# A change to a kernel

A Trainium2 kernel in raw Bass. Each change is traced through the code before it is run; then its result is given, and at the end why.

## The kernel

This version passes the check below. Parts that the changes do not touch are left out, as marked.

~~~python
from contextlib import ExitStack
import numpy as np
import concourse.bass as bass
from concourse import mybir
F32 = mybir.dt.float32
F32R = mybir.dt.float32r
BF16 = mybir.dt.bfloat16
ALU = mybir.AluOpType
ACT = mybir.ActivationFunctionType
AX = mybir.AxisListType
P = 128
B = 16
T = 2
L = T * P
NH = 16
HD = P // NH
G = 4
ROWS = P // G
MAX_HI = 3 * HD
MAX_LO = MAX_HI + 1
LAT = 32
NE = 8
EPS = 1e-5
MASKED = -1e30
class Event:
    def __init__(self, sem, per, base):
        self.sem, self.per, self.base = sem, per, base
    def at(self, seq, n=None):
        return seq * self.per + (self.base + (self.per if n is None else n))
# ... lines 30 to 42 left out
        act.wait_ge(e["xt_ps"].sem, count)
    act.copy(c.xin[:, par], c.X[:, s]).then_inc(e["xin"].sem, 1)
class Core:
# ... lines 46 to 48 left out
        sb = self.sb
        self.made = self.sem("constants_made")
        self.X = sb("X", [P, B, T, P])
        self.ident = sb("ident", [P, P])
        self.ident_r = sb("ident_r", [P, P], F32R)
        self.ident_b = sb("ident_b", [P, P], BF16)
        self.mask_f = sb("mask_f", [P, 2, P])
# ... lines 56 to 62 left out
        self.A = ctx.enter_context(nc.psum_tensor("A", [P, 2, 512], F32))
        self.S = ctx.enter_context(nc.psum_tensor("S", [P, 2, 2, 512], F32))
        self.O = ctx.enter_context(nc.psum_tensor("O", [P, 2, 512], F32))
        self.xin = sb("xin", [P, 2, T, P])
        self.xT = sb("xT", [P, L])
        self.xres = sb("xres", [P, T, P])
        self.res = sb("res", [P, T, P])
        self.stats = sb("stats", [P, T, 6])
        self.mv = sb("mv", [P, T, 2])
        self.ve = sb("ve", [P, T])
        self.rstd = sb("rstd", [P, T])
        self.trig = sb("trig", [P, 2, 2, L])
        self.t12 = sb("t12", [P, 2, 2, L])
        self.rot = sb("rot", [P, 2, L])
        self.hi = sb("hi", [P, 2, L], F32R)
        self.lo = sb("lo", [P, 2, L], F32R)
        self.QS = sb("QS", [P, 2, G, L], F32R)
        self.KS = sb("KS", [P, 2, G, L], F32R)
# ... lines 81 to 85 left out
        self.OT = sb("OT", [P, G, L])
        self.rinv = sb("rinv", [P, T, G, G])
        self.ctx_sb = sb("ctx_sb", [P, T, P])
        self.ctxT = sb("ctxT", [P, L])
    def sb(self, name, shape, dt=F32):
        return self.ctx.enter_context(self.nc.sbuf_tensor(name, shape, dt))
    def sem(self, name):
        return self.ctx.enter_context(self.nc.semaphore(name))
    def events(self, **per):
        for k in per:
            if k not in self.signals:
                self.signals[k] = [self.sem(k), 0]
        out = {k: Event(*[self.signals[k][0], v, self.signals[k][1]]) for k, v in per.items()}
        for k, v in per.items():
            self.signals[k][1] += v * B
        return out
LN_EVENTS = dict(res=1, bn=2, mv=2, ve=1, rstd=1, x=2)
# ... lines 103 to 105 left out
            dve.wait_ge(e["res"].sem, e["res"].at(s))
        dve.bn_stats(c.stats[:, t, :], c.res[:, t, :]).then_inc(e["bn"].sem, 1)
# ... lines 108 to 110 left out
        dve.wait_ge(e["bn"].sem, count)
        dve.bn_aggr(c.mv[:, t, :], c.stats[:, t, :]).then_inc(e["mv"].sem, 1)
# ... lines 113 to 115 left out
    pool.wait_ge(e["mv"].sem, count)
    pool.tensor_tensor(c.ve[:], c.mv[:, :, 1], c.eps[:], ALU.add).then_inc(e["ve"].sem, 1)
    count = held(pool, e["ve"].at(s))
    pool.wait_ge(c.made, 1)
    pool.wait_ge(e["ve"].sem, count)
    pool.tensor_tensor(c.rstd[:], c.ve[:], c.minus_half[:], ALU.pow).then_inc(e["rstd"].sem, 1)
def norm_write(c, e, dve, s):
    dve.wait_ge(e["rstd"].sem, e["rstd"].at(s))
# ... lines 124 to 127 left out
    def __init__(self, c, name, kind, layer, w):
        self.c, self.kind, self.layer, self.w = c, kind, layer, w
        ev = dict(xin=1, xt_ps=1, xt=1, v_ps=1, v=T, hi=1, lo=1, qst_ps=1, qs=1, kst_ps=1, ks=1,
                  p2=6, probs=6, pv=2, ot=2, ctx_ps=1, ctx=2, out_ps=1, xres=1, **LN_EVENTS)
        if kind == "sigmoid":
            ev.update(rot=2, add=1)
        else:
            ev.update(proj_ps=2, t12=4, rot=1, p1=6, rmax=6, mhi=1, m=1, mx_ps=2, qm=2,
                      rinv=2, ctxt_ps=1, ctxt=1)
        if kind == "latent":
            ev.update(lat_ps=1, lbn=T, lmv=T, lve=1, lrstd=1, lnorm=T, lscale=T, lat=T, latt_ps=1, latt=1)
        self.e = c.events(**ev)
        self.rest = None
        self.v_bank = c.O[:, 0] if kind == "latent" else c.A[:, 1]
        self.scale = HD ** -0.5 if kind != "sigmoid" else 2 * HD ** -0.5
# ... lines 143 to 148 left out
                pool.wait_ge(e["xt_ps"].sem, count)
# ... lines 150 to 154 left out
            pool.tensor_copy(c.xin[:, par], c.X[:, s]).then_inc(e["xin"].sem, 1)
# ... lines 156 to 159 left out
                pool.wait_ge(e["res"].sem, count)
# ... lines 161 to 163 left out
                pool.tensor_copy(c.xres[:], c.X[:, s]).then_inc(e["xres"].sem, 1)
# ... lines 165 to 189 left out
        c, e, w, kind = self.c, self.e, self.w, self.kind
        soft = kind != "sigmoid"
        def x_transposes(s, par):
            pe.wait_ge(e["xin"].sem, e["xin"].at(s))
# ... lines 194 to 197 left out
            mm.then_inc(e["xt_ps"].sem, 1)
        def latent(s, par):
            pe.wait_ge(e["xt"].sem, e["xt"].at(s))
# ... lines 201 to 212 left out
            pe.wait_ge(e["xt"].sem, e["xt"].at(s))
# ... lines 214 to 232 left out
                pe.wait_ge(e["xt"].sem, e["xt"].at(s))
# ... lines 234 to 244 left out
                pe.wait_ge(e["hi"].sem, e["hi"].at(s))
                pe.wait_ge(e["lo"].sem, e["lo"].at(s))
                if soft:
                    pe.wait_ge(e["t12"].sem, e["t12"].at(s))
                else:
                    pe.wait_ge(e["xt"].sem, e["xt"].at(s))
# ... lines 251 to 321 left out
        def weighted(s, par, pr, has_front=True):
# ... lines 323 to 333 left out
                    pe.wait_ge(e["res"].sem, e["res"].at(s - 1))
# ... lines 335 to 345 left out
        def out_transposes(s, has_front, last=False):
# ... lines 347 to 350 left out
                    pe.wait_ge(e["xt"].sem, e["xt"].at(s + 2))
# ... lines 352 to 364 left out
        def output(s, par, last=False):
# ... lines 366 to 500 left out
        c, e, w, kind = self.c, self.e, self.w, self.kind
        soft = kind != "sigmoid"
        def x_copy(s):
            act.wait_ge(e["xt_ps"].sem, e["xt_ps"].at(s))
# ... lines 505 to 509 left out
                    act.wait_ge(e["rot"].sem, e["rot"].at(s - 1))
            act.copy(c.xT[:], c.A[:, 0, 0:L]).then_inc(e["xt"].sem, 1)
# ... lines 512 to 517 left out
            act.wait_ge(e["rot"].sem, e["rot"].at(s))
            if begun(s - 1):
                act.wait_ge(e["kst_ps"].sem, e["kst_ps"].at(s - 1))
            act.copy(c.hi[:], c.rot[:]).then_inc(e["hi"].sem, 1)
# ... lines 522 to 605 left out
        c, e, w, kind = self.c, self.e, self.w, self.kind
# ... lines 607 to 631 left out
                dve.wait_ge(e["xin"].sem, e["xin"].at(s))
# ... lines 633 to 652 left out
                    dve.wait_ge(e["rot"].sem, e["rot"].at(s - 1))
# ... lines 654 to 658 left out
                                                 ALU.add, ALU.mult).then_inc(e["t12"].sem, 1)
                dve.wait_ge(e["t12"].sem, e["t12"].at(s))
                if begun(s - 1):
                    dve.wait_ge(e["lo"].sem, e["lo"].at(s - 1))
                if begun(s - 1):
                    dve.wait_ge(e["hi"].sem, e["hi"].at(s - 1))
                dve.tensor_tensor(c.rot[:], c.t12[:, 0], c.t12[:, 1], ALU.add).then_inc(e["rot"].sem, 1)
            else:
                dve.wait_ge(e["xt"].sem, e["xt"].at(s))
                if begun(s - 1):
                    dve.wait_ge(e["lo"].sem, e["lo"].at(s - 1))
                if begun(s - 1):
                    dve.wait_ge(e["hi"].sem, e["hi"].at(s - 1))
                for j in range(2):
                    dve.tensor_scalar(c.rot[:, j, :], c.xT[:], w["sqk"][:, j:j + 1], None,
                                      ALU.mult).then_inc(e["rot"].sem, 1)
        def round_lo(s):
            dve.wait_ge(e["hi"].sem, e["hi"].at(s))
# ... lines 677 to 679 left out
                dve.wait_ge(e["rot"].sem, e["rot"].at(s))
            dve.tensor_tensor(c.lo[:], c.rot[:], c.hi[:].bitcast(F32), ALU.subtract).then_inc(e["lo"].sem, 1)
# ... lines 682 to 734 left out
                    dve.wait_ge(e["add"].sem, e["add"].at(s - 1))
# ... lines 736 to 746 left out
            dve.wait_ge(e["xres"].sem, e["xres"].at(s))
# ... lines 748 to 751 left out
                dve.tensor_tensor(c.res[:], out, c.xres[:], ALU.add).then_inc(e["res"].sem, 1)
# ... lines 753 to 755 left out
                   .then_inc(e["add"].sem, 1)
                dve.wait_ge(e["add"].sem, e["add"].at(s))
                dve.tensor_tensor(c.res[:], c.ctxT[:].rearrange("p (t d) -> p t d", t=T), c.xres[:], ALU.add)\
                   .then_inc(e["res"].sem, 1)
# ... lines 760 to 832 left out
    def __init__(self, c, name, w):
        self.c, self.w = c, w
        self.e = c.events(zero=1, xin=1, xt_ps=1, xt=1, mixed=2, xk=1, xr=1, k_ps=1, relu=1, act=1,
                          r_ps=1, v_ps=1, gate=1, gated=1, xres=1, **LN_EVENTS)
# ... lines 837 to 840 left out
    def pool(self, pool):
        c, e = self.c, self.e
        def tail(s, par):
            if begun(s - 1):
                count = held(pool, e["res"].at(s - 1))
                pool.wait_ge(c.made, 1)
                pool.wait_ge(e["res"].sem, count)
            pool.tensor_copy(c.xres[:], c.X[:, s]).then_inc(e["xres"].sem, 1)
            norm_rstd(c, e, pool, s)
        def step(k, par, has_tail, has_front):
            if has_tail:
                tail(k - 1, 1 - par)
        pipeline(pool, lambda s, par: None, step, tail)
# ... lines 854 to 856 left out
            pe.wait_ge(e["xin"].sem, e["xin"].at(s))
            if begun(s - 2):
                pe.wait_ge(e["xt"].sem, e["xt"].at(s - 2))
# ... lines 860 to 969 left out
    def __init__(self, c, name, w):
        self.c, self.w = c, w
        self.e = c.events(xin=1, xt_ps=1, xt=1, q_ps=1, q=1, kv_ps=1, kv=T, g_ps=1, g=1,
                          o_ps=1, o=1, out_ps=1, xres=1, **LN_EVENTS)
    banks = ChannelMix.banks
    def pool(self, pool):
        c, e, w = self.c, self.e, self.w
        def tail(s, par):
            if begun(s - 1):
                count = held(pool, e["res"].at(s - 1))
                pool.wait_ge(c.made, 1)
                pool.wait_ge(e["res"].sem, count)
            pool.tensor_tensor(c.xres[:], c.X[:, s], w["bo"][:].unsqueeze(1).broadcast_to((P, T, P)), ALU.add).then_inc(e["xres"].sem, 1)
            norm_rstd(c, e, pool, s)
        def step(k, par, has_tail, has_front):
            if has_tail:
                tail(k - 1, 1 - par)
        pipeline(pool, lambda s, par: None, step, tail)
# ... lines 988 to 1020 left out
        def output(s, par):
            b = self.banks(par)
            pe.wait_ge(e["o"].sem, e["o"].at(s))
            for t in range(T):
                mm = pe.matmul(b[2][:, t * P:(t + 1) * P], w["oT"][:, t * P:(t + 1) * P], w["wo"][:], start=True, stop=True)
            mm.then_inc(e["out_ps"].sem, 1)
# ... lines 1027 to 1108 left out
class Mlp:
    def __init__(self, c, name, w, out):
        self.c, self.w, self.out = c, w, out
        self.e = c.events(xin=1, xt_ps=1, xt=1, h_ps=2, ha=2, hd=2, y_ps=1, xres=1, stored=16, **LN_EVENTS)
    banks = ChannelMix.banks
    def pool(self, pool):
        c, e, w = self.c, self.e, self.w
        def tail(s, par):
            if begun(s - 1):
                count = held(pool, e["res"].at(s - 1))
                pool.wait_ge(c.made, 1)
                pool.wait_ge(e["res"].sem, count)
            pool.tensor_tensor(c.xres[:], c.X[:, s], w["b2"][:].unsqueeze(1).broadcast_to((P, T, P)), ALU.add).then_inc(e["xres"].sem, 1)
            norm_rstd(c, e, pool, s)
        def step(k, par, has_tail, has_front):
            if has_tail:
                tail(k - 1, 1 - par)
        pipeline(pool, lambda s, par: None, step, tail)
    def sync(self, sp):
        c, e = self.c, self.e
        with sp.Fori(0, B) as s:
            sp.wait_ge(e["x"].sem, e["x"].at(s))
            sp.dma_start(self.out[s].rearrange("(t p) d -> p t d", t=T), c.X[:, s]).then_inc(e["stored"].sem, 16)
        sp.wait_ge(e["stored"].sem, e["stored"].at(B - 1))
# ... lines 1133 to 1172 left out
    def act(self, act):
# ... lines 1174 to 1182 left out
        def middle(s, par):
# ... lines 1184 to 1186 left out
            for j in range(2):
                act.activation(w["h"][:, par, j], self.banks(par)[2][:, j * L:(j + 1) * L], ACT.Relu,
                               bias=w["b1"][:, j:j + 1]).then_inc(e["ha"].sem, 1)
# ... lines 1190 to 1224 left out
class Experts:
    def __init__(self, c, name, layer, w):
# ... lines 1227 to 1231 left out
        self.e = c.events(xin=1, xt_ps=1, xt=1, lg_ps=1, d=1, ex=1, gate=self.NG, sc=1, z=T, z_ps=1, zT=1,
                          wt_ps=1, wt=1, b_ps=1, acc0=1, zhi=1, zlo=1, h_ps=NE, ha=NE * self.NA, hd=NE * self.ND,
                          y_ps=NE, acc=NE - 1, xres=1, **LN_EVENTS)
        c, hidden = self.c, w["hidden"]
# ... lines 1236 to 1282 left out
    def pe(self, pe):
        c, e, w, NJ = self.c, self.e, self.w, self.NJ
# ... lines 1285 to 1317 left out
        def hidden(s, par, x):
# ... lines 1319 to 1332 left out
            for j in range(NJ):
                bank, col = self.place(j)
                out, chunk = c.S[:, x % 2, bank, col:col + L], slice(j * P, (j + 1) * P)
# ... lines 1336 to 1339 left out
        def output(s, x):
            pe.wait_ge(e["ha"].sem, e["ha"].at(s, (x + 1) * self.NA))
            if self.ND:
                pe.wait_ge(e["hd"].sem, e["hd"].at(s, (x + 1) * self.ND))
            if x >= 2:
                pe.wait_ge(e["acc"].sem, e["acc"].at(s, x - 1))
            else:
                added = e["acc"] if x == 0 else e["res"]
                if begun(s - 1):
                    pe.wait_ge(added.sem, added.at(s - 1))
            for t in range(T):
                for j in range(NJ):
                    mm = pe.matmul(c.O[:, x % 2, t * P:(t + 1) * P], w["h"][:, x % 2, j, t * P:(t + 1) * P],
                                   w["w2"][:, x * NJ + j], start=j == 0, stop=j == NJ - 1)
            mm.then_inc(e["y_ps"].sem, 1)
# ... lines 1355 to 1370 left out
    def act(self, act):
# ... lines 1372 to 1401 left out
        def relu(s, x):
            act.wait_ge(e["h_ps"].sem, e["h_ps"].at(s, x + 1))
            if x >= 2:
                act.wait_ge(e["y_ps"].sem, e["y_ps"].at(s, x - 1))
            else:
                if begun(s - 1):
                    act.wait_ge(e["y_ps"].sem, e["y_ps"].at(s - 1, NE + x - 1))
            for j in range(self.NA):
                bank, col = self.place(j)
                act.activation(w["h"][:, x % 2, j], c.S[:, x % 2, bank, col:col + L], ACT.Relu,
                               bias=w["b1"][:, x * self.NJ + j:x * self.NJ + j + 1]).then_inc(e["ha"].sem, 1)
# ... lines 1413 to 1421 left out
    def dve(self, dve):
        c, e, w, NJ = self.c, self.e, self.w, self.NJ
        def bc(col):
            return col.unsqueeze(2).broadcast_to((P, T, NE))
        def gate(s, par, part):
            n = (0, 2, 5, 9, 13, 17)[part]
            def link(ins):
                nonlocal n
                n += 1
                ins.then_inc(e["gate"].sem, 1)
                count = held(dve, e["gate"].at(s, n))
                dve.wait_ge(c.made, 1)
                dve.wait_ge(e["gate"].sem, count)
            if part == 0:
                dve.wait_ge(e["lg_ps"].sem, e["lg_ps"].at(s))
                lg = c.A[:, 1, 0:T * NE].rearrange("p (t x) -> p t x", x=NE)
# ... lines 1438 to 1458 left out
        def blend_one(s, par, part, link):
            v1, v2, i1, i2 = picks()
# ... lines 1461 to 1480 left out
        def blend_two(s, par, part, link):
            v1, v2, i1, i2 = picks()
            iota = w["iota"][:].unsqueeze(1).broadcast_to((P, T, NE))
# ... lines 1484 to 1493 left out
            else:
                sc_free(s)
                dve.tensor_tensor(w["sc"][:, par], w["oh"][:, 4], bc(w["g"][:, 1]), ALU.mult).then_inc(e["sc"].sem, 1)
        def sc_free(s):
            if begun(s - 2):
                dve.wait_ge(e["wt_ps"].sem, e["wt_ps"].at(s - 2))
            if begun(s - 2):
                dve.wait_ge(e["res"].sem, e["res"].at(s - 2))
        def start_sum(s):
            dve.wait_ge(e["b_ps"].sem, e["b_ps"].at(s))
            dve.wait_ge(e["xres"].sem, e["xres"].at(s))
            dve.tensor_tensor(w["acc0"][:].rearrange("p t d -> p (t d)"), c.A[:, 1, 0:L],
                              c.xres[:].rearrange("p t d -> p (t d)"), ALU.add).then_inc(e["acc0"].sem, 1)
        def relu(s, x):
            dve.wait_ge(e["h_ps"].sem, e["h_ps"].at(s, x + 1))
            if x >= 2:
                dve.wait_ge(e["y_ps"].sem, e["y_ps"].at(s, x - 1))
            else:
                if begun(s - 1):
                    dve.wait_ge(e["y_ps"].sem, e["y_ps"].at(s - 1, NE + x - 1))
            for j in range(self.NA, NJ):
                bank, col = self.place(j)
                dve.tensor_scalar(w["h"][:, x % 2, j], c.S[:, x % 2, bank, col:col + L], w["b1"][:, x * NJ + j:x * NJ + j + 1],
                                  0.0, ALU.add, ALU.max).then_inc(e["hd"].sem, 1)
        def add(s, par, x):
            dve.wait_ge(e["y_ps"].sem, e["y_ps"].at(s, x + 1))
# ... lines 1520 to 1529 left out
            for t in range(T):
                ins = dve.scalar_tensor_tensor(dst[:, t, :], c.O[:, x % 2, t * P:(t + 1) * P], w["sc"][:, par, t, x:x + 1],
                                               src[:, t, :], ALU.mult, ALU.add)
            ins.then_inc((e["res"] if x == NE - 1 else e["acc"]).sem, 1)
        def low(s, par):
            dve.wait_ge(e["zhi"].sem, e["zhi"].at(s))
            if begun(s - 2):
                dve.wait_ge(e["h_ps"].sem, e["h_ps"].at(s - 2))
# ... lines 1538 to 1544 left out
        def step(k, par, has_tail, has_front):
            for x in range(NE):
# ... lines 1547 to 1550 left out
                if x > 0:
                    add(k, par, x - 1)
                if has_front and x == 6:
                    gate(k + 1, 1 - par, 5)
                if has_front and x == 7:
                    low(k + 1, 1 - par)
                if x == 1 and has_tail:
                    norm_write(c, e, dve, k - 1)
            add(k, par, NE - 1)
            norm_stats(c, e, dve, k)
# ... lines 1561 to 1566 stand in the diff
        sb = c.sb
        loads = {n: [] for n in ("consts", "l0", "x0", "x", "moe0", "l1", "l2", "moe2", "l3")}
        def load(group, dst, src):
            loads[group].append((dst, src))
            return dst
        def row(name):
            return d[name].rearrange("(o n) -> o n", o=1).broadcast_to((P, d[name].shape[0]))
        raw_spread = c.probs[:, 0:2].rearrange("p n b g l -> p (n b g l)")[:, 0:4 * G * P]
        load("consts", c.ident[:], d["ident"])
# ... lines 1576 to 1582 left out
        def carve(shapes, at=0):
            got = {}
            for name, shape in shapes.items():
                size = int(np.prod(shape))
                axes = " ".join("abc"[:len(shape)])
                view = work[:, at:at + size]
                got[name] = view.rearrange(f"p ({axes}) -> p {axes}", **dict(zip("abc", shape)))
                at += size
            assert at <= 6 * 2 * G * P
            return got
        w0 = dict(wqk_both=sb("wqk0", [P, 2, 2, P]), wv=sb("wv0", [P, P]), wo=sb("wo0", [P, P]),
# ... lines 1594 to 1599 left out
        w1 = dict(wq=sb("wq1", [P, 2, P]), uk=sb("uk1", [LAT, 2, P]), uv=sb("uv1", [LAT, P]),
# ... lines 1601 to 1616 left out
        w2 = dict(raw_qk=sb("raw_qk", [P, 2]), raw_v=sb("raw_v", [P, P]), sqk=sb("sqk", [P, 2]),
# ... lines 1618 to 1620 left out
        moe = {}
        for layer, hidden in ((0, d["w1_0"].shape[2]), (2, d["w1_2"].shape[2])):
            nj = hidden // P
            moe[layer] = m = dict(
                hidden=hidden, w1=sb(f"ew1_{layer}", [P, NE, hidden]), w2=sb(f"ew2_{layer}", [P, NE * nj, P]),
                b1=sb(f"eb1_{layer}", [P, NE * nj]), b2=sb(f"eb2_{layer}", [NE, P]), gate=sb(f"eg_{layer}", [P, NE]),
                bg=sb(f"ebg_{layer}", [P, NE]))
            load(f"moe{layer}", m["w1"][:], d[f"w1_{layer}"])
            load(f"moe{layer}", m["w2"][:], d[f"w2_{layer}"])
            load(f"moe{layer}", m["b1"][:], d[f"b1_{layer}"])
# ... lines 1631 to 1637 stand in the diff
                      top=sb("top", [P, T]), total=sb("total", [P, T]), inv=sb("inv", [P, T]), g=sb("g", [P, 8, T]),
                      wT=sb("wT", [NE, L]))
        for m in moe.values():
# ... lines 1641 to 1646 stand in the diff
        for dst, name in ((w3["wq"], "wq3"), (w3["wkv"], "wkv3"), (w3["wo"], "wo3"), (w3["bq"], "bq3"), (w3["blocks"], "blocks")):
            load("l3", dst[:], d[name])
        load("l3", w3["bkv"][:], row("bkv3"))
        load("l3", w3["bo"][:], row("bo3"))
        w4 = dict(w1=sb("w1_3", [P, 4 * P]), w2=sb("w2_3", [P, 4, P]), b1=sb("b1_3", [P, 4]), b2=sb("b2_3", [P, P]),
                             xT=w3["xT"], h=shared["h"])
        for dst, name in ((w4["w1"], "w1_3"), (w4["w2"], "w2_3"), (w4["b1"], "b1_3")):
            load("l3", dst[:], d[name])
        load("l3", w4["b2"][:], row("b2_3"))
# ... lines 1656 to 1666 stand in the diff
            eng.wait_ge(loaded[group], 16 * len(loads[group]))
            if n == 0:
                eng.wait_ge(loaded["x0"], 16 * len(loads["x0"]))
                eng.wait_ge(loaded["consts"], 16 * len(loads["consts"]))
                eng.wait_ge(made, N_MADE)
            else:
                eng.wait_ge(phases[n - 1][1].e["x"].sem, phases[n - 1][1].e["x"].at(done))
            return phase
        block = ctx.enter_context(nc.Block())
        @block.sync
        def _(sp):
# ... lines 1678 to 1688 stand in the diff
                enter(pe, n).pe(pe)
# ... lines 1690 to 1696 stand in the diff
        @block.vector
        def _(dve):
            dve.memset(c.V[:], 0.0).then_inc(made, 1)
            dve.memset(c.M[:].bitcast(F32), 0.0).then_inc(made, 1)
            dve.memset(c.ones[:], 1.0).then_inc(made, 1)
            dve.memset(c.eps[:], EPS).then_inc(made, 1)
            dve.memset(c.minus_half[:], -0.5).then_inc(made, 1)
            dve.memset(w1["bqk"][:], 0.0).then_inc(made, 1)
# ... lines 1705 to 1718 stand in the diff
                    dve.tensor_scalar(wm["nu"][:], wm["mu"][:], -1.0, 1.0, ALU.mult, ALU.add).then_inc(signs, 1)
                    dve.wait_ge(loaded["l2"], 16 * len(loads["l2"]))
                    dve.tensor_scalar(w2["neg_qk"][:], w2["raw_qk"][:], 0.0, None, ALU.is_lt).then_inc(signs, 1)
                    dve.tensor_scalar(w2["neg_v"][:], w2["raw_v"][:], 0.0, 0.5, ALU.is_lt, ALU.mult).then_inc(signs, 1)
                    dve.tensor_scalar(w2["sv"][:], w2["raw_v"][:], 0.0, 0.5, ALU.is_gt, ALU.mult).then_inc(signs, 1)
                    dve.wait_ge(signs, 4)
                    dve.scalar_tensor_tensor(w2["sqk"][:], w2["raw_qk"][:], 0.0, w2["neg_qk"][:], ALU.is_gt, ALU.subtract)\
                       .then_inc(signs, 1)
                    dve.tensor_tensor(w2["sv"][:], w2["sv"][:], w2["neg_v"][:], ALU.subtract).then_inc(signs, 1)
                    dve.wait_ge(signs, 6)
                phase.dve(dve)
def shape_constants():
    f = np.float32
    rows = np.arange(P)
# ... lines 1733 to 1743 left out
    half = HD // 2
# ... lines 1745 to 1757 left out
def layout(inputs):
# ... lines 1759 to 1776 left out
    for layer, pre, names in ((0, "L0_ffn_", ("gate_w", "w1", "b1", "w2", "b2")), (2, "L2_ffn_", ("Wg", "W1", "b1", "W2", "b2"))):
        gate, w1, b1, w2, b2 = (a[pre + n] for n in names)
# ... lines 1779 to 1803 left out
~~~

## The check

Each version is built for the chip and then run in the instruction-level simulator with its race detector on. The run must end, and the outputs must be finite and agree with the reference within bounds. A version can fail by a data race, a semaphore race, a deadlock, NaN or inf, wrong values, a read of memory that it has not written, or a refusal by the build. The simulator fills memory that was never written with NaN and refuses most reads of bytes that still belong to an earlier tile.

## Change 1, to the kernel above

~~~diff
--- before.py
+++ after.py
@@ -1561,6 +1561,329 @@
             if has_front:
                 start_sum(k + 1)
         pipeline(dve, front, step, lambda s, par: norm_write(c, e, dve, s))
+class Routed:
+    SLOTS = 256
+    def __init__(self, c, name, layer, w):
+        self.c, self.layer, self.w = c, layer, w
+        self.K = 1 if layer == 0 else 2
+        self.hidden = w["hidden"]
+        self.NJ = self.hidden // P
+        self.NA = self.NJ // 2
+        self.NT = (self.K * B * L + NE * (self.SLOTS - 1)) // self.SLOTS
+        self.e = c.events(**{"res": 1, "bn": 2, "mv": 2, "ve": 1, "rstd": 1, "nmr": 1, "x": 2})
+        names = ("xt_ps", "xt", "lg", "gate", "ex", "rank_ps", "za", "zd", "scat", "tx_ps", "hi", "lo", "whi", "wlo",
+                 "w2c", "h_ps", "ha", "hd", "y_ps", "yg", "in0", "in1", "out0", "out1", "got0", "got1", "got2", "got3")
+        self.s = {n: c.sem(f"{name}_{n}") for n in names}
+        nc = c.nc
+        self.rows = nc.dram_tensor(f"{name}_rows", [self.NT * self.SLOTS, P], F32, kind="Internal").ap()
+        self.made = nc.dram_tensor(f"{name}_made", [self.NT * self.SLOTS, P], F32, kind="Internal").ap()
+        self.LOGITS, self.WEIGHT, self.CHOSEN, self.SLOT, self.TILES = 3, 26, 24, 41, 44
+    def pool(self, pool):
+        c, s, w, e = self.c, self.s, self.w, self.e
+        n2 = self.NJ * P
+        def fetch(j):
+            par = j % 2
+            x = pool.value_load(w["te"][0:1, j:j + 1], min_val=0, max_val=NE - 1)
+            if j >= 2:
+                pool.wait_ge(s["y_ps"], j - 1)
+                pool.wait_ge(s["ha"], (j - 1) * self.NA)
+                pool.wait_ge(s["hd"], (j - 1) * self.NA)
+                pool.wait_ge(s["yg"], j - 1)
+            pool.tensor_copy(w["b1c"][:, par, 0:self.NJ], w["b1x"][:, x, :]).then_inc(s["w2c"], 1)
+            pool.tensor_copy(w["w2c"][:, par, 0:n2], w["w2x"][:, x, :]).then_inc(s["w2c"], 1)
+            pool.tensor_copy(w["b2c"][:, par], w["b2x"][:, x, :]).then_inc(s["w2c"], 1)
+        pool.wait_ge(s["gate"], self.SLOT)
+        for n in range(B * T):
+            q, t = n // T, n % T
+            if q < w["z_act"]:
+                pool.wait_ge(s["za"], n + 1)
+            else:
+                pool.wait_ge(s["zd"], q - w["z_act"] + 1)
+            pool.indirect_dma_start(self.rows, bass.IndirectOffsetOnAxis(w["sli"][:, n:n + 1], 0), w["z"][:, q, t, :],
+                                    None).then_inc(s["scat"], 16)
+        pool.wait_ge(s["gate"], self.TILES)
+        for j in range(self.NT):
+            fetch(j)
+        pool.wait_ge(s["out0"], 16 * ((self.NT + 1) // 2))
+        pool.wait_ge(s["out1"], 16 * (self.NT // 2))
+        def gather(q):
+            if q >= 4:
+                pool.wait_ge(e["res"].sem, e["res"].at(q - 4))
+            for t in range(T):
+                pool.indirect_dma_start(w["yt"][:, q % 4, t, :], None, self.made,
+                                        bass.IndirectOffsetOnAxis(w["sli"][:, 2 * q + t:2 * q + t + 1], 0))\
+                    .then_inc(s[f"got{q % 4}"], 16)
+        def scales(g):
+            at = slice(8 * g, 8 * g + 8)
+            pool.wait_ge(e["mv"].sem, e["mv"].at(4 * g + 3))
+            pool.tensor_tensor(w["ves"][:, at], w["mvs"][:, at, 1], w["epss"][:], ALU.add).then_inc(e["ve"].sem, 2)
+            pool.tensor_tensor(w["minus"][:, at], w["zeros"][:, 0:8], w["mvs"][:, at, 0], ALU.subtract).then_inc(e["ve"].sem, 2)
+            pool.wait_ge(e["ve"].sem, e["ve"].at(4 * g + 3))
+            pool.tensor_tensor(w["rstds"][:, at], w["ves"][:, at], w["halves"][:], ALU.pow).then_inc(e["rstd"].sem, 4)
+            pool.wait_ge(e["rstd"].sem, e["rstd"].at(4 * g + 3))
+            pool.tensor_tensor(w["nmr"][:, at], w["minus"][:, at], w["rstds"][:, at], ALU.mult).then_inc(e["nmr"].sem, 4)
+        for q in range(4):
+            gather(q)
+        for g in range(4):
+            for q in range(4 * g + 4, min(4 * g + 8, B)):
+                gather(q)
+            scales(g)
+    def sync(self, sp):
+        s, w = self.s, self.w
+        def load(j):
+            if j >= 2:
+                sp.wait_ge(s["tx_ps"], j - 1)
+            sp.dma_start(self.c.xin[:, j % 2], self.rows[j * self.SLOTS:(j + 1) * self.SLOTS].rearrange("(t p) d -> p t d", t=T))\
+              .then_inc(s[f"in{j % 2}"], 16)
+        def store(j):
+            sp.wait_ge(s["yg"], j + 1)
+            sp.dma_start(self.made[j * self.SLOTS:(j + 1) * self.SLOTS].rearrange("(t p) d -> p t d", t=T), w["yg"][j % 2])\
+              .then_inc(s[f"out{j % 2}"], 16)
+        sp.wait_ge(s["scat"], 16 * B * T)
+        for j in range(self.NT):
+            load(j)
+            if j >= 2:
+                store(j - 2)
+        store(self.NT - 2)
+        store(self.NT - 1)
+    def pe(self, pe):
+        c, s, w, NJ, NA = self.c, self.s, self.w, self.NJ, self.NA
+        def transposes(q):
+            if q >= 2:
+                pe.wait_ge(s["xt"], q - 1)
+            for t in range(T):
+                mm = pe.transpose(c.S[:, q % 2, 0, t * P:(t + 1) * P], c.X[:, q, t, :], c.ident[:])
+            mm.then_inc(s["xt_ps"], 1)
+        def logits(q):
+            pe.wait_ge(s["xt"], q + 1)
+            for t in range(T):
+                n = 2 * q + t
+                mm = pe.matmul(c.A[:, 1, n * NE:(n + 1) * NE], c.rot[:, q % 2, t * P:(t + 1) * P], w["gate"][:],
+                               start=True, stop=True)
+            mm.then_inc(s["lg"], 1)
+        for q in range(B):
+            transposes(q)
+            if q > 0:
+                logits(q - 1)
+        logits(B - 1)
+        pe.wait_ge(s["gate"], self.CHOSEN)
+        pe.matmul(c.O[:, 0, 0:B * T * NE], w["earlier"][:], w["ohb"][:], start=True, stop=True)
+        pe.matmul(c.O[:, 1, 0:B * T * NE], w["ones_b"][:], w["ohb"][:], start=True, stop=True).then_inc(s["rank_ps"], 1)
+        def tile_transposes(j):
+            pe.wait_ge(s[f"in{j % 2}"], 16 * (j // 2 + 1))
+            if j >= 2:
+                pe.wait_ge(s["hi"], j - 1)
+                pe.wait_ge(s["lo"], j - 1)
+            for t in range(T):
+                mm = pe.transpose(c.A[:, j % 2, t * P:(t + 1) * P], c.xin[:, j % 2, t, :], c.ident[:])
+            mm.then_inc(s["tx_ps"], 1)
+        def hidden(j):
+            par = j % 2
+            pe.wait_ge(s["lo"], j + 1)
+            pe.wait_ge(s["wlo"], j + 1)
+            if j >= 2:
+                pe.wait_ge(s["ha"], (j - 1) * NA)
+                pe.wait_ge(s["hd"], (j - 1) * NA)
+            for n in range(NJ):
+                half, col = n // NA, (n % NA) * L
+                out, chunk = c.S[:, par, half, col:col + L], slice(n * P, (n + 1) * P)
+                pe.matmul(out, w["whi"][par][:, chunk], c.hi[:, par], start=True, stop=False)
+                pe.matmul(out, w["whi"][par][:, chunk], c.lo[:, par], start=False, stop=False)
+                mm = pe.matmul(out, w["wlo"][par][:, chunk], c.hi[:, par], start=False, stop=True)
+                if n % NA == NA - 1:
+                    mm.then_inc(s["h_ps"], 1)
+        def output(j):
+            par = j % 2
+            pe.wait_ge(s["ha"], (j + 1) * NA)
+            pe.wait_ge(s["hd"], (j + 1) * NA)
+            pe.wait_ge(s["w2c"], 3 * j + 3)
+            if j >= 2:
+                pe.wait_ge(s["yg"], j - 1)
+            for t in range(T):
+                for n in range(NJ):
+                    mm = pe.matmul(c.O[:, par, t * P:(t + 1) * P], w["h"][:, par, n, t * P:(t + 1) * P],
+                                   w["w2c"][:, par, n * P:(n + 1) * P], start=n == 0, stop=n == NJ - 1)
+            mm.then_inc(s["y_ps"], 1)
+        tile_transposes(0)
+        for j in range(self.NT):
+            hidden(j)
+            if j + 1 < self.NT:
+                tile_transposes(j + 1)
+            if j > 0:
+                output(j - 1)
+        output(self.NT - 1)
+    def act(self, act):
+        c, s, w, e, NJ, NA = self.c, self.s, self.w, self.e, self.NJ, self.NA
+        for q in range(B):
+            act.wait_ge(s["xt_ps"], q + 1)
+            if q >= 2:
+                act.wait_ge(s["lg"], q - 1)
+            act.copy(c.rot[:, q % 2], c.S[:, q % 2, 0, 0:L]).then_inc(s["xt"], 1)
+        act.wait_ge(s["gate"], self.LOGITS)
+        act.activation(w["EX"], w["LG"], ACT.Exp).then_inc(s["ex"], 1)
+        if self.layer == 0:
+            act.wait_ge(s["gate"], self.WEIGHT)
+            for n in range(2 * w["z_act"]):
+                act.activation(w["z"][:, n // T, n % T, :], c.X[:, n // T, n % T, :], ACT.Copy, scale=w["wt"][:, n:n + 1])\
+                   .then_inc(s["za"], 1)
+        def weights_hi(j):
+            x = act.value_load(w["te"][0:1, j:j + 1], min_val=0, max_val=NE - 1)
+            if j >= 2:
+                act.wait_ge(s["h_ps"], 2 * (j - 1))
+                act.wait_ge(s["wlo"], j - 1)
+            act.copy(w["whi"][j % 2], w["w1"][:, x, :]).then_inc(s["whi"], 1)
+        def rows_hi(j):
+            act.wait_ge(s["tx_ps"], j + 1)
+            if j >= 2:
+                act.wait_ge(s["h_ps"], 2 * (j - 1))
+                act.wait_ge(s["lo"], j - 1)
+            act.copy(c.hi[:, j % 2], c.A[:, j % 2, 0:L]).then_inc(s["hi"], 1)
+        def relu(j):
+            par = j % 2
+            act.wait_ge(s["h_ps"], 2 * j + 1)
+            act.wait_ge(s["w2c"], 3 * j + 1)
+            if j >= 2:
+                act.wait_ge(s["y_ps"], j - 1)
+            for n in range(NA):
+                act.activation(w["h"][:, par, n], c.S[:, par, 0, n * L:(n + 1) * L], ACT.Relu, bias=w["b1c"][:, par, n:n + 1])\
+                   .then_inc(s["ha"], 1)
+        act.wait_ge(s["gate"], self.TILES)
+        weights_hi(0)
+        rows_hi(0)
+        for j in range(self.NT):
+            if j + 1 < self.NT:
+                weights_hi(j + 1)
+                rows_hi(j + 1)
+            relu(j)
+        for q in range(B):
+            act.wait_ge(e["nmr"].sem, e["nmr"].at(q))
+            for t in range(T):
+                n = 2 * q + t
+                act.activation(c.X[:, q, t, :], c.X[:, q, t, :], ACT.Identity, bias=w["nmr"][:, n:n + 1],
+                               scale=w["rstds"][:, n:n + 1]).then_inc(e["x"].sem, 1)
+    def dve(self, dve):
+        c, s, w, e, NJ, NA = self.c, self.s, self.w, self.e, self.NJ, self.NA
+        N = B * T
+        n = 0
+        def link(ins):
+            nonlocal n
+            n += 1
+            ins.then_inc(s["gate"], 1)
+            dve.wait_ge(s["gate"], n)
+        def by_token(col):
+            return col.unsqueeze(2).broadcast_to((P, N, NE))
+        def by_expert(r):
+            return r.unsqueeze(1).broadcast_to((P, N, NE))
+        LG, EX, PR, T1, OH1, OH2, C = (w[k][:, :, :] for k in ("LG", "EX", "PR", "T1", "OH1", "OH2", "C"))
+        tok = w["tok"]
+        mx, total, inv, v1, m1, v2, m2, last = (tok[:, k] for k in range(8))
+        dve.wait_ge(s["lg"], B)
+        link(dve.tensor_tensor(LG, c.A[:, 1, 0:N * NE].rearrange("p (j x) -> p j x", x=NE), by_expert(w["bg"][:]), ALU.add))
+        link(dve.tensor_reduce(mx, LG, AX.X, ALU.max, negate=True))
+        link(dve.tensor_tensor(LG, LG, by_token(mx), ALU.add))
+        dve.wait_ge(s["ex"], 1)
+        link(dve.tensor_reduce(total, EX, AX.X, ALU.add))
+        link(dve.reciprocal(inv, total))
+        link(dve.tensor_tensor(PR, EX, by_token(inv), ALU.mult))
+        link(dve.tensor_reduce(v1, PR, AX.X, ALU.max))
+        link(dve.tensor_tensor(T1, PR, by_token(v1), ALU.is_equal))
+        link(dve.tensor_tensor(T1, T1, by_expert(w["down"][:]), ALU.mult))
+        link(dve.tensor_reduce(m1, T1, AX.X, ALU.max))
+        link(dve.tensor_tensor(OH1, by_expert(w["down"][:]), by_token(m1), ALU.is_equal))
+        link(dve.scalar_tensor_tensor(C, OH1, -2.0, PR, ALU.mult, ALU.add))
+        link(dve.tensor_reduce(v2, C, AX.X, ALU.max))
+        link(dve.tensor_tensor(T1, C, by_token(v2), ALU.is_equal))
+        link(dve.tensor_tensor(T1, T1, by_expert(w["down"][:]), ALU.mult))
+        link(dve.tensor_reduce(m2, T1, AX.X, ALU.max))
+        link(dve.tensor_tensor(OH2, by_expert(w["down"][:]), by_token(m2), ALU.is_equal))
+        link(dve.tensor_tensor(T1, OH1, OH2, ALU.add))
+        link(dve.tensor_tensor(C, T1, PR, ALU.mult))
+        link(dve.scalar_tensor_tensor(T1, C, 0.0, by_expert(w["up"][:]), ALU.is_gt, ALU.mult))
+        link(dve.tensor_reduce(last, T1, AX.X, ALU.max))
+        link(dve.tensor_tensor(OH1, by_expert(w["up"][:]), by_token(last), ALU.is_equal))
+        link(dve.tensor_tensor(T1, C, OH1, ALU.mult))
+        link(dve.tensor_copy(w["ohb"][:].rearrange("p (j x) -> p j x", x=NE), OH1))
+        assert n == self.CHOSEN
+        link(dve.tensor_reduce(w["wt"][:], T1, AX.X, ALU.add))
+        link(dve.memset(tok[:, 0], 0.0))
+        assert n == self.WEIGHT
+        counts, full, ends, starts, shift = (w["per"][:, k] for k in range(5))
+        totals, upto = w["totals"], w["upto"]
+        dve.wait_ge(s["rank_ps"], 1)
+        link(dve.tensor_copy(totals.rearrange("p (x j) -> p x j", x=NE), c.O[:, 1, 0:N * NE].rearrange("p (j x) -> p x j", x=NE)))
+        link(dve.tensor_tensor_scan(upto, totals, totals, 0.0, ALU.add, ALU.max))
+        by_x = totals.rearrange("p (x j) -> p x j", x=NE)
+        link(dve.tensor_reduce(counts, by_x, AX.X, ALU.add))
+        link(dve.tensor_tensor(w["over"][:], counts.unsqueeze(2).broadcast_to((P, NE, 16)),
+                               w["steps"][:].unsqueeze(1).broadcast_to((P, NE, 16)), ALU.is_gt))
+        link(dve.tensor_reduce(full, w["over"][:], AX.X, ALU.add))
+        link(dve.tensor_tensor_scan(ends, full, full, 0.0, ALU.add, ALU.max))
+        link(dve.tensor_tensor(starts, ends, full, ALU.subtract))
+        link(dve.tensor_tensor(shift, upto.rearrange("p (x j) -> p x j", x=NE)[:, :, N - 1], counts, ALU.subtract))
+        link(dve.scalar_tensor_tensor(shift, starts, float(self.SLOTS), shift, ALU.mult, ALU.subtract))
+        link(dve.tensor_tensor(upto, upto, totals, ALU.subtract))
+        link(dve.tensor_tensor(upto.rearrange("p (x j) -> p x j", x=NE), upto.rearrange("p (x j) -> p x j", x=NE),
+                               shift.unsqueeze(2).broadcast_to((P, NE, N)), ALU.add))
+        link(dve.tensor_tensor(T1, c.O[:, 0, 0:N * NE].rearrange("p (j x) -> p j x", x=NE),
+                               upto.rearrange("p (x j) -> p j x", x=NE), ALU.add))
+        link(dve.tensor_tensor(T1, T1, OH1, ALU.mult))
+        link(dve.tensor_reduce(mx, T1, AX.X, ALU.add))
+        link(dve.tensor_copy(w["sli"][:], mx))
+        assert n == self.SLOT
+        link(dve.tensor_tensor(w["past"][:, 0:self.NT], w["tiles"][:, 0:self.NT].unsqueeze(2).broadcast_to((P, self.NT, NE)),
+                               ends.unsqueeze(1).broadcast_to((P, self.NT, NE)), ALU.is_ge))
+        link(dve.tensor_reduce(w["tef"][:, 0:self.NT], w["past"][:, 0:self.NT], AX.X, ALU.add))
+        link(dve.tensor_scalar(w["te"][:, 0:self.NT], w["tef"][:, 0:self.NT], float(NE - 1), None, ALU.min))
+        assert n == self.TILES
+        for q in range(w["z_act"], B):
+            dve.tensor_tensor(w["z"][:, q], c.X[:, q], w["wt"][:, 2 * q:2 * q + 2].unsqueeze(2).broadcast_to((P, T, P)),
+                              ALU.mult).then_inc(s["zd"], 1)
+        def weights_lo(j):
+            x = dve.value_load(w["te"][0:1, j:j + 1], min_val=0, max_val=NE - 1)
+            dve.wait_ge(s["whi"], j + 1)
+            if j >= 2:
+                dve.wait_ge(s["h_ps"], 2 * (j - 1))
+            dve.tensor_tensor(w["wlo"][j % 2], w["w1"][:, x, :], w["whi"][j % 2].bitcast(F32), ALU.subtract).then_inc(s["wlo"], 1)
+        def rows_lo(j):
+            dve.wait_ge(s["hi"], j + 1)
+            if j >= 2:
+                dve.wait_ge(s["h_ps"], 2 * (j - 1))
+            dve.tensor_tensor(c.lo[:, j % 2], c.A[:, j % 2, 0:L], c.hi[:, j % 2].bitcast(F32), ALU.subtract).then_inc(s["lo"], 1)
+        def relu(j):
+            par = j % 2
+            dve.wait_ge(s["h_ps"], 2 * j + 2)
+            dve.wait_ge(s["w2c"], 3 * j + 1)
+            if j >= 2:
+                dve.wait_ge(s["y_ps"], j - 1)
+            for k in range(NA):
+                dve.tensor_scalar(w["h"][:, par, NA + k], c.S[:, par, 1, k * L:(k + 1) * L], w["b1c"][:, par, NA + k:NA + k + 1],
+                                  0.0, ALU.add, ALU.max).then_inc(s["hd"], 1)
+        def finish(j):
+            dve.wait_ge(s["y_ps"], j + 1)
+            dve.wait_ge(s["w2c"], 3 * j + 3)
+            if j >= 2:
+                dve.wait_ge(s[f"out{j % 2}"], 16 * (j // 2))
+            dve.tensor_tensor(w["yg"][j % 2], c.O[:, j % 2, 0:L].rearrange("p (t d) -> p t d", t=T),
+                              w["b2c"][:, j % 2].unsqueeze(1).broadcast_to((P, T, P)), ALU.add).then_inc(s["yg"], 1)
+        weights_lo(0)
+        rows_lo(0)
+        for j in range(self.NT):
+            if j + 1 < self.NT:
+                weights_lo(j + 1)
+                rows_lo(j + 1)
+            relu(j)
+            if j > 0:
+                finish(j - 1)
+        finish(self.NT - 1)
+        for q in range(B):
+            dve.wait_ge(s[f"got{q % 4}"], 32 * (q // 4 + 1))
+            dve.tensor_tensor(c.X[:, q], c.X[:, q], w["yt"][:, q % 4], ALU.add).then_inc(e["res"].sem, 1)
+            for t in range(T):
+                dve.wait_ge(e["res"].sem, e["res"].at(q))
+                dve.bn_stats(w["stat"][:, 2 * q + t, :], c.X[:, q, t, :]).then_inc(e["bn"].sem, 1)
+            for t in range(T):
+                dve.wait_ge(e["bn"].sem, e["bn"].at(q, t + 1))
+                dve.bn_aggr(w["mvs"][:, 2 * q + t, :], w["stat"][:, 2 * q + t, :]).then_inc(e["mv"].sem, 1)
 def build(nc, x, out, d):
     with ExitStack() as ctx:
         c = Core(nc, ctx)
@@ -1631,7 +1954,7 @@
             load(f"moe{layer}", m["b2"][:], d[f"b2_{layer}"])
             load(f"moe{layer}", m["gate"][:], d[f"gate_{layer}"])
         load("moe0", moe[0]["bg"][:], row("bg_0"))
-        shared = dict(iota=sb("iota", [P, NE]), w1_lo=sb("ew1_lo", [P, NE * d["w1_0"].shape[2]], F32R),
+        shared = dict(iota=sb("iota", [P, NE]), w1_lo=sb("ew1_lo", [P, NE * d["w1_2"].shape[2]], F32R),
                       **carve(dict(h=(2, 4, L), zT=(2, L), z=(T, P), acc0=(T, P), acc=(T, P))), lg=sb("lg", [P, T, NE]), d=sb("d", [P, T, NE]),
                       ex=sb("ex", [P, T, NE]), pr=sb("pr", [P, T, NE]), v8=sb("v8", [P, T, NE]), f8=sb("f8", [P, T, NE]),
                       i8=sb("i8", [P, T, NE], mybir.dt.uint32), sc=sb("sc", [P, 2, T, NE]), oh=sb("oh", [P, 5, T, NE]),
@@ -1641,6 +1964,29 @@
             for k, v in shared.items():
                 m[k] = v
         load("consts", shared["iota"][:], row("iota"))
+        m0 = moe[0]
+        nj0 = m0["hidden"] // P
+        nt0 = (B * L + NE * 255) // 256
+        routed = dict(
+            hidden=m0["hidden"], w1=m0["w1"], gate=m0["gate"], bg=m0["bg"], z_act=10,
+            b1x=m0["b1"][:].rearrange("p (x n) -> p x n", n=nj0),
+            w2x=m0["w2"][:].rearrange("p (x n) d -> p x (n d)", n=nj0), b2x=sb("b2x", [P, NE, P]),
+            **carve(dict(z=(B, T, P), h=(2, 4, L))), yt=c.OT[:].rearrange("p g (t d) -> p g t d", t=T),
+            yg=[c.ctx_sb[:], c.ctxT[:].rearrange("p (t d) -> p t d", t=T)],
+            whi=[c.QS[:, k].rearrange("p g l -> p (g l)")[:, 0:m0["hidden"]] for k in range(2)],
+            wlo=[c.KS[:, k].rearrange("p g l -> p (g l)")[:, 0:m0["hidden"]] for k in range(2)],
+            w2c=c.t12[:].rearrange("p s j l -> p s (j l)"), b1c=sb("b1c", [P, 2, nj0]), b2c=sb("b2c", [P, 2, P]),
+            ohb=sb("ohb", [P, B * T * NE], BF16), tok=sb("tok", [P, 8, B * T]), wt=sb("wt", [P, B * T]),
+            sli=sb("sli", [P, B * T], mybir.dt.uint32), totals=c.xres[:].rearrange("p t d -> p (t d)"), upto=c.res[:].rearrange("p t d -> p (t d)"),
+            per=sb("per", [P, 5, NE]), over=sb("over", [P, NE, 16]), steps=sb("steps", [P, 16]), tiles=sb("tiles", [P, 40]),
+            past=sb("past", [P, 40, NE]), tef=sb("tef", [P, 40]), te=sb("te", [P, 40], mybir.dt.int32),
+            down=sb("down", [P, NE]), up=sb("up", [P, NE]), earlier=sb("earlier", [P, P], BF16), ones_b=sb("ones_b", [P, P], BF16),
+            mvs=sb("mvs", [P, B * T, 2]), stat=sb("stat", [P, B * T, 6]), ves=sb("ves", [P, B * T]), minus=sb("minus", [P, B * T]),
+            rstds=sb("rstds", [P, B * T]), nmr=sb("nmr", [P, B * T]), epss=sb("epss", [P, 8]), halves=sb("halves", [P, 8]),
+            zeros=sb("zeros", [P, P]), **{k: sb(f"route_{k}", [P, B * T, NE]) for k in ("T1", "OH1", "OH2")},
+            **{k: c.OT[:, i].rearrange("p (n x) -> p n x", x=NE) for i, k in enumerate(("LG", "EX", "PR", "C"))})
+        load("moe0", routed["b2x"][:].rearrange("p x n -> p (x n)"),
+             d["b2_0"].rearrange("(o x) n -> o (x n)", o=1).broadcast_to((P, NE * P)))
         w3 = dict(wq=sb("wq3", [P, P]), wkv=sb("wkv3", [P, 2 * P]), wo=sb("wo3", [P, P]), bq=sb("bq3", [P, 1]),
                              bkv=sb("bkv3", [P, 2 * P]), bo=sb("bo3", [P, P]), blocks=sb("blocks", [P, P]),
                              **carve(dict(xT=(2, L), q=(2, L), kv=(2, T, 2 * P), g=(P,), oT=(L,)), at=8 * L))
@@ -1656,11 +2002,12 @@
         loaded = {g: c.sem(f"loaded_{g}") for g in loads}
         made = c.made
         signs = c.sem("signs")
-        phases = [("l0", Attention(c, "rope0", "rope", 0, w0)), ("moe0", Experts(c, "moe0", 0, moe[0])),
+        phases = [("l0", Attention(c, "rope0", "rope", 0, w0)), ("moe0", Routed(c, "moe0", 0, routed)),
                   ("l1", Attention(c, "latent1", "latent", 1, w1)), ("l1", ChannelMix(c, "mix1", wm)),
                   ("l2", Attention(c, "sigmoid2", "sigmoid", None, w2)), ("moe2", Experts(c, "moe2", 2, moe[2])),
                   ("l3", LinearAttention(c, "linear3", w3)), ("l3", Mlp(c, "mlp3", w4, out))]
-        N_MADE = 13
+        N_MADE = 27
+        zeroed = c.sem("rows_zeroed")
         phases[0][1].rest = loaded["x"], 16 * len(loads["x"])
         def enter(eng, n, done=B - 1):
             group, phase = phases[n]
@@ -1678,11 +2025,19 @@
             for group in ("consts", "l0", "x0", "x", "moe0", "l1", "l2", "moe2", "l3"):
                 for dst, src in loads[group]:
                     sp.dma_start(dst, src).then_inc(loaded[group], 16)
+            rows = phases[1][1].rows
+            sp.wait_ge(made, N_MADE)
+            sp.dma_start(rows.rearrange("(n p) d -> p n d", p=P),
+                         routed["zeros"][:].unsqueeze(1).broadcast_to((P, rows.shape[0] // P, P))).then_inc(zeroed, 16)
+            phases[1][1].sync(sp)
             phases[-1][1].sync(sp)
         @block.gpsimd
         def _(pool):
             for n in range(len(phases)):
-                enter(pool, n, B - 2).pool(pool)
+                phase = enter(pool, n, B - 2)
+                if n == 1:
+                    pool.wait_ge(zeroed, 16)
+                phase.pool(pool)
         @block.tensor
         def _(pe):
             for n in range(len(phases)):
@@ -1690,7 +2045,7 @@
         @block.scalar
         def _(act):
             for n in range(len(phases)):
-                if n in (1, 5):
+                if n == 5:
                     group, phase = phases[n]
                     phase.split_hi(act, phases[n - 1][1].e, loaded[group], 16 * len(loads[group]))
                 enter(act, n, B - 2).act(act)
@@ -1705,14 +2060,27 @@
             dve.memset(moe[2]["bg"][:], 0.0).then_inc(made, 1)
             dve.wait_ge(made, 1)
             dve.memset(c.V[:, :, :, :, HD:HD + 1].rearrange("p a t h o -> p (a t h) o"), 1.0).then_inc(made, 1)
+            dve.memset(routed["epss"][:], EPS).then_inc(made, 1)
+            dve.memset(routed["halves"][:], -0.5).then_inc(made, 1)
+            dve.memset(routed["zeros"][:], 0.0).then_inc(made, 1)
+            dve.memset(routed["ones_b"][:], 1.0).then_inc(made, 1)
             dve.wait_ge(loaded["consts"], 16 * len(loads["consts"]))
+            for k in range(5):
+                dve.tensor_scalar(routed["tiles"][:, 8 * k:8 * k + 8], shared["iota"][:], 1.0, 8.0 * k, ALU.mult, ALU.add)\
+                   .then_inc(made, 1)
+            for k in range(2):
+                dve.tensor_scalar(routed["steps"][:, 8 * k:8 * k + 8], shared["iota"][:], 256.0, 2048.0 * k, ALU.mult, ALU.add)\
+                   .then_inc(made, 1)
+            dve.tensor_scalar(routed["down"][:], shared["iota"][:], -1.0, 8.0, ALU.mult, ALU.add).then_inc(made, 1)
+            dve.tensor_scalar(routed["up"][:], shared["iota"][:], 1.0, 1.0, ALU.mult, ALU.add).then_inc(made, 1)
+            dve.tensor_scalar(routed["earlier"][:], c.mask_f[:, 0], 0.0, None, ALU.is_lt).then_inc(made, 1)
             dve.tensor_copy(c.ident_r[:], c.ident[:]).then_inc(made, 1)
             dve.tensor_copy(c.ident_b[:], c.ident[:]).then_inc(made, 1)
             dve.tensor_copy(c.mask_q[:], c.mask_f[:, 0]).then_inc(made, 1)
             dve.tensor_copy(c.mask_k[:], c.mask_f[:, 1]).then_inc(made, 1)
             dve.tensor_copy(c.spread[:].rearrange("p a g l -> p (a g l)"), raw_spread).then_inc(made, 1)
             for n in range(len(phases)):
-                if n in (1, 5):
+                if n == 5:
                     phases[n][1].split_lo(dve)
                 phase = enter(dve, n)
                 if n == 2:
~~~

### Trace

1. Hunks in order.
 - `class Routed` (phase 1): sorts tokens by expert into DRAM `rows`, runs 256-row tiles, stores to DRAM `made`, and gathers into `yt`. It uses banks A, S, O, buffers xin, rot, hi, lo, QS, KS, t12, OT, ctx_sb, ctxT, xres, res, probs, and 28 private semaphores.
 - `w1_lo` is resized to layer 2's hidden width.
 - The `routed` dict adds small tables and carved views, plus a `b2x` load.
 - `phases[1]` becomes Routed, `N_MADE` 13→27, and `zeroed` is added.
 - SP zeroes `rows` and runs Routed.sync. Pool waits `zeroed`.
 - `split_hi`/`split_lo` run only for n == 5.
 - DVE makes 14 more constants.

2. Constant count. Old: V, M, ones, eps, minus_half, bqk, moe2 bg, V ones = 8, plus 5 copies = 13. New: 4 memsets + 5 tiles + 2 steps + down, up, earlier = 14. 27 agrees. The iota readers sit behind `dve.wait_ge(loaded["consts"], ...)`.

3. Sizes. NT = (4096 + 8*255)//256 = 6136//256 = 23, below the 40 columns of `tiles`. Carve: z 16*2*128 = 4096, h 2*4*256 = 2048, sum 6144 = 6*2*4*128, exactly the assert's bound. LG, EX, PR, C are each 32*8 = 256 = one OT row. `w2c` is [P,2,512] and `h` has four chunks, so NJ ≤ 4 is needed. The hidden width is an input not printed. With 512, S uses columns 0..511 of each half bank and weights fill 512 of QS's 1024. New SBUF is about 15 KiB per partition, partly returned by `w1_lo` if layer 2 is narrower; the total cannot be formed.

4. Gate numbering. LG add, negated max, subtract = 3 (LOGITS). total 4, inv 5, PR 6, v1 7, T1 8 and 9, m1 10, OH1 11, C 12, v2 13, T1 14 and 15, m2 16, OH2 17, T1 18, C 19, T1 20, last 21, OH1 22, T1 23, ohb 24 (CHOSEN). wt 25, memset 26 (WEIGHT). copy 27, scan 28, counts 29, over 30, full 31, ends 32, starts 33, shift 34 and 35, upto 36 and 37, T1 38 and 39, mx 40, sli 41 (SLOT). past 42, tef 43, te 44. All asserts hold. Each link waits for its own increment; by the Trainium skill (Vector engine page) the DRAIN after each op does not make a same-engine read after write safe, and a semaphore does.

5. Does the slot arithmetic hold? `scan` with add then max gives inclusive sums, as totals are nonnegative. shift = starts*256 − (tokens of earlier experts), and upto minus totals is exclusive, so the sum is start + earlier columns of that expert. O[:,0] adds earlier partitions, provided `earlier[k,p]` is 1 for k < p. That orientation rests on mask_f, whose contents are left out. Slots stay below 23*256. An expert with 4096 tokens counts steps 0..3840 = 16 tiles. te clamps 8 to 7 for unused tiles. The values convert exactly.

6. Logit pipeline. `transposes(q)` waits xt ≥ q−1, so S[:, q%2, 0] was copied for q−2; `act.copy` into rot waits lg ≥ q−1; `logits(q)` waits xt ≥ q+1. q=0, 7 and 15 fit. DVE reads A[:,1] only after lg ≥ 16. ACT enters on x(14), but every ACT read follows xt_ps, and PE entered on x(15). The two rank matmuls use O banks 0 and 1; the single increment on the second suffices since matmuls complete in program order. PE next writes A[:,1] for tile 1, after gate ≥ 24, hence after the LG read.

7. Scatter. ACT emits 20 za (q<10) and DVE 6 zd; Pool waits n+1 or q−9, matching. All `rows` zeroing finishes first: `pool.wait_ge(zeroed, 16)`. SP waits scat ≥ 512 = 32*16. Slots are distinct, so unordered scatters do not overlap by address. A detector charging a scatter with the whole of `rows` would object, but nothing printed says it does.

8. Tile loop buffers. xin: `load(j)` waits tx_ps ≥ j−1. A: PE waits hi and lo ≥ j−1; DVE reads the bank only after hi ≥ j+1, so ACT and DVE are never on one bank together. hi/lo and whi/wlo are rewritten after h_ps ≥ 2(j−1); whi also waits wlo ≥ j−1, hi waits lo ≥ j−1. S: hidden waits ha, hd of j−2; ACT reads half 0 while PE writes half 1, a different bank. O: output waits yg ≥ j−1; for j=0,1 its hd wait places it after DVE's rank reads. w2c/b1c/b2c: fetch waits y_ps, ha, hd, yg of j−2; readers wait 3j+1 or 3j+3. yg: finish(2) waits out0 ≥ 16, finish(22) waits out0 ≥ 176 = 11 stores.

9. Does the loop deadlock? SP at j=2 issues load(2), then store(0) waits yg 1. DVE reaches finish(0) after rows_lo(2), which needs tx_ps 3, whose load(2) was already issued. PE order is hidden 0, tt 1, hidden 1, tt 2, output 0, hidden 2, tt 3. tt 3 needs load(3), after store(0), after finish(0), after output 0, which PE issued earlier. The pattern repeats with shift 1. At the end no load remains, stores 21 and 22 close, and Pool waits out0 192 = 16*12 and out1 176 = 16*11.

10. Gather and norm. Each slot's got semaphore takes 2*16 = 32 per use, with the next use behind res(q−4). scales(0) waits mv(3) = base+8; gather(4..7) before it needs only res(0..3), so no cycle. Totals for 16: res 16, bn 32, mv 32, ve 4*4 = 16, rstd 16, nmr 16, x 32, matching the event declarations. ACT's in-place X write follows nmr, which follows mv and so bn_stats. The increments of 2 and 4 on Pool instructions stand beside the skill overview's "compute semaphores by 1"; whether the build rejects larger ones is not stated.

11. Dynamic index. `value_load` runs 23 times each on Pool, ACT and DVE after gate 44, with bounds 0..7. Registers could run short if never reused; the Trainium skill does not give a register limit. Vector operands are legal: one PSUM input at most, and Pool touches SBUF only. DMA never touches PSUM.

12. Handoff. Phase 2 readers wait x(15) or x(14). Buffers last read by DMA (yg in ctx_sb/ctxT) are closed by Pool's out0/out1 waits, which precede the gathers and therefore x. V with its ones column and M are untouched. Phase 5's split still runs on a `w1_lo` of its own width.

13. Weighing: no printed line yields a fault. Remaining risks are a build limit (registers, space, increment size) and the mask orientation. The riskiest access is the gather from `made`, closed by `pool.wait_ge(s["out0"], 16 * ((self.NT + 1) // 2))` and its out1 twin. The forecast is a pass.

Verdict before the run: it passes the check (chance of passing: 73 in 100).

### Result

The version passed the check. It also gave the right result on a Trainium2 chip.

## Why change 1 passed

A near version deadlocked:

~~~text
DeadlockException: Deadlock detected!
simulate(): machine quiescent with 29 timeline(s) still parked — deadlock:
  core 0 I-1411: parked on SemWait { wait: SyncWait { sync_type: semaphore, id: 133, ant_name: Some("ve"), wait_mode: sem_ge_imm, wait_value: Some(36), wait_reg: None }, receive_overhead_ns: 8 }
  core 0 I-16362: parked on SemWait { wait: SyncWait { sync_type: semaphore, id: 148, ant_name: Some("nmr"), wait_mode: sem_ge_imm, wait_value: Some(8), wait_reg: None }, receive_overhead_ns: 8 }
[cut]
~~~

From that version to this one:

~~~diff
--- before.py
+++ after.py
@@ -1571,5 +1571,5 @@
         self.NA = self.NJ // 2
         self.NT = (self.K * B * L + NE * (self.SLOTS - 1)) // self.SLOTS
-        self.e = c.events(**{"res": 1, "bn": 2, "mv": 2, "ve": 4, "rstd": 4, "nmr": 4, "x": 2})
+        self.e = c.events(**{"res": 1, "bn": 2, "mv": 2, "ve": 1, "rstd": 1, "nmr": 1, "x": 2})
         names = ("xt_ps", "xt", "lg", "gate", "ex", "rank_ps", "za", "zd", "scat", "tx_ps", "hi", "lo", "whi", "wlo",
                  "w2c", "h_ps", "ha", "hd", "y_ps", "yg", "in0", "in1", "out0", "out1", "got0", "got1", "got2", "got3")
@@ -1619,7 +1619,7 @@
             pool.tensor_tensor(w["ves"][:, at], w["mvs"][:, at, 1], w["epss"][:], ALU.add).then_inc(e["ve"].sem, 2)
             pool.tensor_tensor(w["minus"][:, at], w["zeros"][:, 0:8], w["mvs"][:, at, 0], ALU.subtract).then_inc(e["ve"].sem, 2)
-            pool.wait_ge(e["ve"].sem, e["ve"].at(4 * g))
+            pool.wait_ge(e["ve"].sem, e["ve"].at(4 * g + 3))
             pool.tensor_tensor(w["rstds"][:, at], w["ves"][:, at], w["halves"][:], ALU.pow).then_inc(e["rstd"].sem, 4)
-            pool.wait_ge(e["rstd"].sem, e["rstd"].at(4 * g))
+            pool.wait_ge(e["rstd"].sem, e["rstd"].at(4 * g + 3))
             pool.tensor_tensor(w["nmr"][:, at], w["minus"][:, at], w["rstds"][:, at], ALU.mult).then_inc(e["nmr"].sem, 4)
         for q in range(4):
~~~

The easiest break was between the increments that `scales(g)` makes and the values that `Event.at` expects. `at(seq)` is `seq * per + base + per`, and `events` reserves `per * B` for later phases. Each `scales(g)` serves four samples and adds 4 in all to each of ve, rstd and nmr, so the true rate is 1 per sample and 16 per phase.

The near version declared `"ve": 4, "rstd": 4, "nmr": 4`. The first attention phase leaves ve at 16. At g = 1 Pool waited on `e["ve"].at(4 * g)` = 4*4 + 16 + 4 = 36, the printed value, while two groups raise ve only to 24. The other park, nmr ≥ 8, is likely ACT's `e["nmr"].at(q)` at q = 1, with base 0: 4 + 0 + 4 = 8, while the first group gives 4. No later increment could come, since Pool itself was parked.

The passing line `"ve": 1, "rstd": 1, "nmr": 1` with `at(4 * g + 3)` asks for 16 + 4 = 20 at g = 0 and 24 at g = 1, exactly what arrives. ACT's nmr waits 1 to 4 are met by the first group. The reserve of 16 also keeps the next phase's base true. The rule comes from the code; the message confirms the two values.

The trace in hindsight. The forecast was right. Step 10 decided it: it totalled "ve 4*4 = 16, rstd 16, nmr 16" against the declarations, which is the relation that the near version broke. It did not work out the individual waits of 20, 24 and nmr 1 to 4. 

The result settles step 10's doubt on increments of 2 and 4 from Pool instructions, step 11's on registers, step 3's on space and step 7's on the scatters: the build, simulator and detector accepted them. Right values in the simulator and on the chip also support the NJ ≤ 4 that step 3 needs.

To carry over. When one instruction serves several samples and raises a semaphore by more than one, check that the declared rate per sample equals increments divided by samples, and work out the second group's wait, since the first can be met even with a wrong rate.
